# The first level of the layer-2 product sum moves from a GpSimd add to an accumulating DMA, with a deeper product ring, a smaller tree buffer and a re-skewed summing pipeline

A Trainium2 kernel in raw Bass, reviewed for correctness before it was run.

## The reference

~~~python
import numpy as np
import jax
import jax.numpy as jnp
def _softmax(x, axis=-1):
    return jax.nn.softmax(x, axis=axis)
def _gelu(x):
    return jax.nn.gelu(x, approximate=True)
def _silu(x):
    return jax.nn.silu(x)
def _sigmoid(x):
    return jax.nn.sigmoid(x)
def _layernorm(x, axis=-1, eps=1e-05):
    m = jnp.mean(x, axis=axis, keepdims=True)
    v = jnp.var(x, axis=axis, keepdims=True)
    return (x - m) / jnp.sqrt(v + eps)
def _scatter_add(tgt, idx, src, axis=0):
    return tgt.at[idx].add(src)
def _segment_sum(src, seg, n):
    return jax.ops.segment_sum(src, seg, n)
kernel_name = 'mk_dlrm_tower_d1_rec_r8_c0af91'
def setup_inputs(seed: int=0):
    np.random.seed(seed)
    _w = jnp.asarray
    def _rec_inputs():
        import jax
        import jax.numpy as jnp
        _tk = jax.random.key(seed)
        dense_ctx = jax.random.normal(jax.random.fold_in(_tk, 190), (1024, 16), jnp.float32)
        ids = jnp.stack([jax.random.randint(jax.random.fold_in(_tk, 200 + f), (1024,), 0, v, jnp.int32) for f, v in enumerate([1000, 12500, 1250, 12500, 12500, 125000, 1250, 1000, 1000, 1250, 12500, 1000, 125000, 1000, 12500, 1000, 12500, 12500, 12500, 1000, 125000, 1250, 12500, 12500, 125000, 1250, 12500, 12500, 125000, 125000, 12500, 1000, 1250, 1250, 12500, 12500, 12500, 1250, 12500])], axis=1)
        tbl_0 = 0.05 * jax.random.normal(jax.random.fold_in(_tk, 500 + 0), (1000, 16), jnp.float32)
        tbl_1 = 0.05 * jax.random.normal(jax.random.fold_in(_tk, 500 + 1), (12500, 16), jnp.float32)
        tbl_2 = 0.05 * jax.random.normal(jax.random.fold_in(_tk, 500 + 2), (1250, 16), jnp.float32)
        tbl_3 = 0.05 * jax.random.normal(jax.random.fold_in(_tk, 500 + 3), (12500, 16), jnp.float32)
        tbl_4 = 0.05 * jax.random.normal(jax.random.fold_in(_tk, 500 + 4), (12500, 16), jnp.float32)
        tbl_5 = 0.05 * jax.random.normal(jax.random.fold_in(_tk, 500 + 5), (125000, 16), jnp.float32)
        tbl_6 = 0.05 * jax.random.normal(jax.random.fold_in(_tk, 500 + 6), (1250, 16), jnp.float32)
        tbl_7 = 0.05 * jax.random.normal(jax.random.fold_in(_tk, 500 + 7), (1000, 16), jnp.float32)
        tbl_8 = 0.05 * jax.random.normal(jax.random.fold_in(_tk, 500 + 8), (1000, 16), jnp.float32)
        tbl_9 = 0.05 * jax.random.normal(jax.random.fold_in(_tk, 500 + 9), (1250, 16), jnp.float32)
        tbl_10 = 0.05 * jax.random.normal(jax.random.fold_in(_tk, 500 + 10), (12500, 16), jnp.float32)
        tbl_11 = 0.05 * jax.random.normal(jax.random.fold_in(_tk, 500 + 11), (1000, 16), jnp.float32)
        tbl_12 = 0.05 * jax.random.normal(jax.random.fold_in(_tk, 500 + 12), (125000, 16), jnp.float32)
        tbl_13 = 0.05 * jax.random.normal(jax.random.fold_in(_tk, 500 + 13), (1000, 16), jnp.float32)
        tbl_14 = 0.05 * jax.random.normal(jax.random.fold_in(_tk, 500 + 14), (12500, 16), jnp.float32)
        tbl_15 = 0.05 * jax.random.normal(jax.random.fold_in(_tk, 500 + 15), (1000, 16), jnp.float32)
        tbl_16 = 0.05 * jax.random.normal(jax.random.fold_in(_tk, 500 + 16), (12500, 16), jnp.float32)
        tbl_17 = 0.05 * jax.random.normal(jax.random.fold_in(_tk, 500 + 17), (12500, 16), jnp.float32)
        tbl_18 = 0.05 * jax.random.normal(jax.random.fold_in(_tk, 500 + 18), (12500, 16), jnp.float32)
        tbl_19 = 0.05 * jax.random.normal(jax.random.fold_in(_tk, 500 + 19), (1000, 16), jnp.float32)
        tbl_20 = 0.05 * jax.random.normal(jax.random.fold_in(_tk, 500 + 20), (125000, 16), jnp.float32)
        tbl_21 = 0.05 * jax.random.normal(jax.random.fold_in(_tk, 500 + 21), (1250, 16), jnp.float32)
        tbl_22 = 0.05 * jax.random.normal(jax.random.fold_in(_tk, 500 + 22), (12500, 16), jnp.float32)
        tbl_23 = 0.05 * jax.random.normal(jax.random.fold_in(_tk, 500 + 23), (12500, 16), jnp.float32)
        tbl_24 = 0.05 * jax.random.normal(jax.random.fold_in(_tk, 500 + 24), (125000, 16), jnp.float32)
        tbl_25 = 0.05 * jax.random.normal(jax.random.fold_in(_tk, 500 + 25), (1250, 16), jnp.float32)
        tbl_26 = 0.05 * jax.random.normal(jax.random.fold_in(_tk, 500 + 26), (12500, 16), jnp.float32)
        tbl_27 = 0.05 * jax.random.normal(jax.random.fold_in(_tk, 500 + 27), (12500, 16), jnp.float32)
        tbl_28 = 0.05 * jax.random.normal(jax.random.fold_in(_tk, 500 + 28), (125000, 16), jnp.float32)
        tbl_29 = 0.05 * jax.random.normal(jax.random.fold_in(_tk, 500 + 29), (125000, 16), jnp.float32)
        tbl_30 = 0.05 * jax.random.normal(jax.random.fold_in(_tk, 500 + 30), (12500, 16), jnp.float32)
        tbl_31 = 0.05 * jax.random.normal(jax.random.fold_in(_tk, 500 + 31), (1000, 16), jnp.float32)
        tbl_32 = 0.05 * jax.random.normal(jax.random.fold_in(_tk, 500 + 32), (1250, 16), jnp.float32)
        tbl_33 = 0.05 * jax.random.normal(jax.random.fold_in(_tk, 500 + 33), (1250, 16), jnp.float32)
        tbl_34 = 0.05 * jax.random.normal(jax.random.fold_in(_tk, 500 + 34), (12500, 16), jnp.float32)
        tbl_35 = 0.05 * jax.random.normal(jax.random.fold_in(_tk, 500 + 35), (12500, 16), jnp.float32)
        tbl_36 = 0.05 * jax.random.normal(jax.random.fold_in(_tk, 500 + 36), (12500, 16), jnp.float32)
        tbl_37 = 0.05 * jax.random.normal(jax.random.fold_in(_tk, 500 + 37), (1250, 16), jnp.float32)
        tbl_38 = 0.05 * jax.random.normal(jax.random.fold_in(_tk, 500 + 38), (12500, 16), jnp.float32)
        _rk = jax.random.fold_in(_tk, 7)
        W_top1 = 0.0606339 * jax.random.normal(jax.random.fold_in(_tk, 801), (272, 512), jnp.float32)
        W_top2 = 0.0441942 * jax.random.normal(jax.random.fold_in(_tk, 802), (512, 256), jnp.float32)
        W_top3 = 0.0625 * jax.random.normal(jax.random.fold_in(_tk, 803), (256, 1), jnp.float32)
        b_top1 = jnp.zeros((512,), jnp.float32)
        b_top2 = jnp.zeros((256,), jnp.float32)
        return (dense_ctx, ids, tbl_0, tbl_1, tbl_2, tbl_3, tbl_4, tbl_5, tbl_6, tbl_7, tbl_8, tbl_9, tbl_10, tbl_11, tbl_12, tbl_13, tbl_14, tbl_15, tbl_16, tbl_17, tbl_18, tbl_19, tbl_20, tbl_21, tbl_22, tbl_23, tbl_24, tbl_25, tbl_26, tbl_27, tbl_28, tbl_29, tbl_30, tbl_31, tbl_32, tbl_33, tbl_34, tbl_35, tbl_36, tbl_37, tbl_38, W_top1, b_top1, W_top2, b_top2, W_top3)
    dense_ctx, ids, tbl_0, tbl_1, tbl_2, tbl_3, tbl_4, tbl_5, tbl_6, tbl_7, tbl_8, tbl_9, tbl_10, tbl_11, tbl_12, tbl_13, tbl_14, tbl_15, tbl_16, tbl_17, tbl_18, tbl_19, tbl_20, tbl_21, tbl_22, tbl_23, tbl_24, tbl_25, tbl_26, tbl_27, tbl_28, tbl_29, tbl_30, tbl_31, tbl_32, tbl_33, tbl_34, tbl_35, tbl_36, tbl_37, tbl_38, W_top1, b_top1, W_top2, b_top2, W_top3 = _rec_inputs()
    def _L0_rec_setup():
        import jax, jax.numpy as jnp
        import numpy as np
        B, M, D = (1024, 39, 16)
        S1, S2 = (128, 128)
        def _cin_layer(x0, xk, W, b):
            out = jnp.einsum('bhd,bmd,shm->bsd', xk, x0, W) + b[None, :, None]
            return jax.nn.relu(out)
        key = jax.random.key(seed)
        k0, k1, k2 = jax.random.split(key, 3)
        x0 = jax.random.normal(k0, (B, M, D), dtype=jnp.float32)
        W1 = jax.random.normal(k1, (S1, M, M), dtype=jnp.float32) * 0.05
        b1 = jnp.zeros((S1,), dtype=jnp.float32)
        W2 = jax.random.normal(k2, (S2, S1, M), dtype=jnp.float32) * 0.05
        b2 = jnp.zeros((S2,), dtype=jnp.float32)
        return {'x0': x0, 'W1': W1, 'b1': b1, 'W2': W2, 'b2': b2}
    _L0_rec_all = _L0_rec_setup()
    _L0_rec_in = {k: v for k, v in _L0_rec_all.items() if k in ('W1', 'b1', 'W2', 'b2')}
    del _L0_rec_all
    return {'dense_ctx': dense_ctx, 'ids': ids, 'tbl_0': tbl_0, 'tbl_1': tbl_1, 'tbl_2': tbl_2, 'tbl_3': tbl_3, 'tbl_4': tbl_4, 'tbl_5': tbl_5, 'tbl_6': tbl_6, 'tbl_7': tbl_7, 'tbl_8': tbl_8, 'tbl_9': tbl_9, 'tbl_10': tbl_10, 'tbl_11': tbl_11, 'tbl_12': tbl_12, 'tbl_13': tbl_13, 'tbl_14': tbl_14, 'tbl_15': tbl_15, 'tbl_16': tbl_16, 'tbl_17': tbl_17, 'tbl_18': tbl_18, 'tbl_19': tbl_19, 'tbl_20': tbl_20, 'tbl_21': tbl_21, 'tbl_22': tbl_22, 'tbl_23': tbl_23, 'tbl_24': tbl_24, 'tbl_25': tbl_25, 'tbl_26': tbl_26, 'tbl_27': tbl_27, 'tbl_28': tbl_28, 'tbl_29': tbl_29, 'tbl_30': tbl_30, 'tbl_31': tbl_31, 'tbl_32': tbl_32, 'tbl_33': tbl_33, 'tbl_34': tbl_34, 'tbl_35': tbl_35, 'tbl_36': tbl_36, 'tbl_37': tbl_37, 'tbl_38': tbl_38, 'W_top1': W_top1, 'b_top1': b_top1, 'W_top2': W_top2, 'b_top2': b_top2, 'W_top3': W_top3, 'L0_rec_W1': _L0_rec_in['W1'], 'L0_rec_b1': _L0_rec_in['b1'], 'L0_rec_W2': _L0_rec_in['W2'], 'L0_rec_b2': _L0_rec_in['b2']}
def reference(dense_ctx, ids, tbl_0, tbl_1, tbl_2, tbl_3, tbl_4, tbl_5, tbl_6, tbl_7, tbl_8, tbl_9, tbl_10, tbl_11, tbl_12, tbl_13, tbl_14, tbl_15, tbl_16, tbl_17, tbl_18, tbl_19, tbl_20, tbl_21, tbl_22, tbl_23, tbl_24, tbl_25, tbl_26, tbl_27, tbl_28, tbl_29, tbl_30, tbl_31, tbl_32, tbl_33, tbl_34, tbl_35, tbl_36, tbl_37, tbl_38, W_top1, b_top1, W_top2, b_top2, W_top3, L0_rec_W1, L0_rec_b1, L0_rec_W2, L0_rec_b2):
    import jax
    import jax.numpy as jnp
    def _L0_rec_ref(x0, W1, b1, W2, b2):
        import jax, jax.numpy as jnp
        import numpy as np
        B, M, D = (1024, 39, 16)
        S1, S2 = (128, 128)
        def _cin_layer(x0, xk, W, b):
            out = jnp.einsum('bhd,bmd,shm->bsd', xk, x0, W) + b[None, :, None]
            return jax.nn.relu(out)
        x1 = _cin_layer(x0, x0, W1, b1)
        x2 = _cin_layer(x0, x1, W2, b2)
        p1 = x1.sum(axis=-1)
        p2 = x2.sum(axis=-1)
        return jnp.concatenate([p1, p2], axis=-1)
    e = jnp.stack([tbl_0[ids[:, 0]], tbl_1[ids[:, 1]], tbl_2[ids[:, 2]], tbl_3[ids[:, 3]], tbl_4[ids[:, 4]], tbl_5[ids[:, 5]], tbl_6[ids[:, 6]], tbl_7[ids[:, 7]], tbl_8[ids[:, 8]], tbl_9[ids[:, 9]], tbl_10[ids[:, 10]], tbl_11[ids[:, 11]], tbl_12[ids[:, 12]], tbl_13[ids[:, 13]], tbl_14[ids[:, 14]], tbl_15[ids[:, 15]], tbl_16[ids[:, 16]], tbl_17[ids[:, 17]], tbl_18[ids[:, 18]], tbl_19[ids[:, 19]], tbl_20[ids[:, 20]], tbl_21[ids[:, 21]], tbl_22[ids[:, 22]], tbl_23[ids[:, 23]], tbl_24[ids[:, 24]], tbl_25[ids[:, 25]], tbl_26[ids[:, 26]], tbl_27[ids[:, 27]], tbl_28[ids[:, 28]], tbl_29[ids[:, 29]], tbl_30[ids[:, 30]], tbl_31[ids[:, 31]], tbl_32[ids[:, 32]], tbl_33[ids[:, 33]], tbl_34[ids[:, 34]], tbl_35[ids[:, 35]], tbl_36[ids[:, 36]], tbl_37[ids[:, 37]], tbl_38[ids[:, 38]]], axis=1)
    z = _L0_rec_ref(e, L0_rec_W1, L0_rec_b1, L0_rec_W2, L0_rec_b2)
    z = z.reshape(z.shape[0], -1)
    h = jnp.concatenate([z, dense_ctx], axis=1)
    h = jnp.maximum(h @ W_top1 + b_top1, 0.0)
    h = jnp.maximum(h @ W_top2 + b_top2, 0.0)
    y = h @ W_top3
    return y
_drawn_inputs = setup_inputs
def setup_inputs(seed=0):
    import zlib
    import numpy as np
    out = dict(_drawn_inputs(seed))
    spreads = {'b_top1': (0.0, 0.1),
     'b_top2': (0.0, 0.1),
     'L0_rec_b1': (0.0, 0.1),
     'L0_rec_b2': (0.0, 0.1)}
    factors = {'tbl_0': 4.674,
     'tbl_1': 4.495,
     'tbl_2': 6.971,
     'tbl_3': 6.178,
     'tbl_4': 6.773,
     'tbl_5': 7.276,
     'tbl_6': 5.991,
     'tbl_7': 4.59,
     'tbl_8': 8.0,
     'tbl_9': 7.782,
     'tbl_10': 6.045,
     'tbl_11': 5.594,
     'tbl_12': 5.576,
     'tbl_14': 7.806,
     'tbl_15': 6.325,
     'tbl_16': 7.431,
     'tbl_17': 4.893,
     'tbl_18': 5.405,
     'tbl_19': 4.499,
     'tbl_20': 8.0,
     'tbl_21': 3.288,
     'tbl_22': 8.0,
     'tbl_23': 7.22,
     'tbl_24': 7.754,
     'tbl_25': 5.057,
     'tbl_26': 4.465,
     'tbl_27': 6.443,
     'tbl_28': 8.0,
     'tbl_29': 5.207,
     'tbl_30': 4.851,
     'tbl_31': 3.054,
     'tbl_32': 8.0,
     'tbl_33': 7.722,
     'tbl_34': 7.758,
     'tbl_35': 7.267,
     'tbl_36': 8.0,
     'tbl_37': 8.0,
     'tbl_38': 6.5,
     'tbl_13': 4.079}
    for name, (base, spread) in spreads.items():
        noise = np.random.default_rng([zlib.crc32(name.encode()), seed]).standard_normal(out[name].shape)
        drawn = base * np.exp(spread * noise) if base else spread * noise
        out[name] = jnp.asarray(drawn.astype(out[name].dtype))
    for name, factor in factors.items():
        out[name] = (out[name] * factor).astype(out[name].dtype)
    return out
~~~

## The kernel before

This version passed the check below.

~~~python
from contextlib import ExitStack
import numpy as np
import concourse.bass as bass
from concourse import mybir
F32 = mybir.dt.float32
F32R = mybir.dt.float32r
BF16 = mybir.dt.bfloat16
I32 = mybir.dt.int32
ALU = mybir.AluOpType
ACT = mybir.ActivationFunctionType
AX = mybir.AxisListType
P = 128
B, M, D = 1024, 39, 16
S = 128
NCTX, N1, N2 = 16, 512, 256
DC = 4
CH = DC * P
TILES = B // P
CPT = D // DC
CHUNKS = TILES * CPT
CTS = CHUNKS * DC
PARTS = 3
KP = 3
NF = 7
NK = M // 2 + 1
NSPREAD = 1 + NF
F_ROWS = [M * min(KP, NK - KP * t) for t in range(NF)]
MB = 4
NB = -(-M // MB)
BANK_M = [range(MB * k, min(MB * k + MB, M)) for k in range(NB)]
A_BANKS = (1, 3, 5, 7)
V_BANKS = tuple(k for k in range(NB) if k not in A_BANKS)
NA, NV = len(A_BANKS), len(V_BANKS)
V_BEFORE = [sum(len(BANK_M[k]) for k in V_BANKS[:i]) for i in range(NV + 1)]
VM = V_BEFORE[NV]
GB = DC * NB
SPREAD_AT = (3, 5, 8, 11, 14, 17, 20, 23)
CONTRACT_AT = (11, 14, 17, 20, 23, 26, 28)
ECOPY_AT = 0
ACOPY_AT = 4
MAKE_AT = tuple(g + 1 for g in SPREAD_AT[1:])
X1_AT = 29
X1L_AT = 33
P1_AT = 36
PARTS_AT = (25, 27, 31, 38)
MERGE_AT = 21
FOLD_AT = 24
MLP_AT = (6, 12, 20, 28)
F_RING = 3
P_RING = 3
E_SLOTS = 3
def spread_matrices():
    sel = np.zeros((PARTS * M, NSPREAD, P), np.float32)
    for part in range(PARTS):
        for k in range(KP):
            for h in range(M):
                sel[part * M + h, 0, k * M + h] = 1.0
                for t in range(NF):
                    if KP * t + k < NK:
                        sel[part * M + (h + KP * t + k) % M, 1 + t, k * M + h] = 1.0
    return sel
def pair_weights(w1):
    w1 = np.asarray(w1)
    ahead = np.zeros((P, NF, S), w1.dtype)
    back = np.zeros((P, NF, S), w1.dtype)
    for t in range(NF):
        for k in range(KP * t, min(KP * t + KP, NK)):
            for h in range(M):
                p = (k - KP * t) * M + h
                ahead[p, t] = w1[:, h, (h + k) % M]
                if k:
                    back[p, t] = w1[:, (h + k) % M, h]
    return ahead, back
def build(nc, dram, tables, out):
    with ExitStack() as ctx:
        def sb(name, shape, dt=F32):
            return ctx.enter_context(nc.sbuf_tensor(name, shape, dt))
        def ps(name, shape, dt=F32):
            return ctx.enter_context(nc.psum_tensor(name, shape, dt))
        def sem(name):
            return ctx.enter_context(nc.semaphore(name))
        w2h = sb("w2h", [P, M * S], F32R)
        w2l = sb("w2l", [P, M * S], F32R)
        w1 = sb("w1", [P, NF, S])
        spread = sb("spread", [P, NSPREAD, P], BF16)
        wt1 = sb("wt1", [P, 3, N1])
        wt2 = sb("wt2", [P, N1 // P, N2])
        wt3 = sb("wt3", [P, N2 // P])
        bias1 = sb("bias1", [P, 1])
        b2_row = sb("b2_row", [P, S])
        biast1 = sb("biast1", [P, N1 // P])
        biast2 = sb("biast2", [P, N2 // P])
        ident = sb("ident", [P, P], BF16)
        ident_f = sb("ident_f", [P, P])
        ctx_t = sb("ctx_t", [P, B])
        idx = sb("idx", [P, TILES, M], I32)
        emb = sb("emb", [P, E_SLOTS, M * D])
        rest = sb("rest", [P, M * D])
        embp = sb("embp", [P, PARTS, M * D], BF16)
        e_t = sb("e_t", [P, 2, CH], BF16)
        a_sb = sb("a_sb", [P, 2, CH])
        zf = sb("zf", [P, F_RING, CH])
        x1h = sb("x1h", [P, 2, CH], F32R)
        x1l = sb("x1l", [P, 2, CH], F32R)
        p1acc = sb("p1acc", [P, CH])
        prod = sb("prod", [P, P_RING, NA, CH])
        tree = sb("tree", [P, 2, 2 * CH])
        a_sum = sb("a_sum", [P, 2, DC, S])
        acc = sb("acc", [P, 2, 2, DC, S])
        t_sum = sb("t_sum", [P, DC, S])
        p2acc = sb("p2acc", [P, DC, S])
        p1 = sb("p1", [P, P])
        p2 = sb("p2", [P, S])
        p2t = sb("p2t", [P, P])
        h1 = sb("h1", [P, N1 // P, P])
        h2 = sb("h2", [P, N2 // P, P])
        y = sb("y", [P, TILES])
        w2_f = prod[:, :, :, :].rearrange("p r a n -> p (r a n)")[:, 0:M * S]
        spread_f = tree[:, :, :].rearrange("p r n -> p (r n)")[0:PARTS * M, 0:NSPREAD * P]
        w1_back = tree[:, :, :].rearrange("p r n -> p (r n)")[:, 2 * CH:2 * CH + NF * S]
        bank_f = ps("bank_f", [P, 2, CH])
        l1_acc = ps("l1_acc", [P, CH])
        misc = ps("misc", [P, CH])
        bank_a = ps("bank_a", [P, 2, CH])
        bank_v = ps("bank_v", [P, 2, CH])
        misc_t = misc[:, :].bitcast(BF16)
        w2_stage = [(bank_a, 0), (bank_a, 1), (bank_v, 0), (bank_v, 1)]
        back_stage = bank_f[:, :, :].rearrange("p r n -> p (r n)")[:, 0:NF * S]
        in_idx0, in_idx, in_spread, in_ident = sem("in_idx0"), sem("in_idx"), sem("in_spread"), sem("in_ident")
        in_w1, in_w2, in_small = sem("in_w1"), sem("in_w2"), sem("in_small")
        in_emb = [sem(f"in_emb{s}") for s in range(E_SLOTS)]
        out_done = sem("out_done")
        const_cast, back_staged, w1_summed = sem("const_cast"), sem("back_staged"), sem("w1_summed")
        w2h_cast, w2_staged, w2l_made = sem("w2h_cast"), sem("w2_staged"), sem("w2l_made")
        parts_step = sem("parts_step")
        transposed, et_ready = sem("transposed"), sem("et_ready")
        f_spread, a_copied, f_made, f_used = sem("f_spread"), sem("a_copied"), sem("f_made"), sem("f_used")
        x1_relu, x1h_done, x1l_done, l1_free = sem("x1_relu"), sem("x1h_done"), sem("x1l_done"), sem("l1_free")
        p1_done = sem("p1_done")
        bank_ready, a_free, v_step = sem("bank_ready"), sem("a_free"), sem("v_step")
        sum4, sum2, sum1, sum0 = sem("sum4"), sem("sum2"), sem("sum1"), sem("sum0")
        merge_step, p2_done = sem("merge_step"), sem("p2_done")
        mlp_mm, mlp_act = sem("mlp_mm"), sem("mlp_act")
        def wait(eng, s, value):
            if value > 0:
                eng.wait_ge(s, value)
        W2_PIECES = [(CH * k, min(CH * k + CH, M * S)) for k in range(NB)]
        def gathers_before(ct):
            return min((TILES - 1) * M, -(-M * (ct + 7) // 16))
        def v_steps(ct, i):
            return ct * VM + V_BEFORE[i]
        block = ctx.enter_context(nc.Block())
        @block.sync
        def _(sp):
            sp.dma_start(idx[:, 0, :], dram["ids"][0:P, :]).then_inc(in_idx0, 16)
            sp.dma_start(spread_f, dram["spread"]).then_inc(in_spread, 16)
            sp.dma_start(ident_f[:, :], dram["ident"]).then_inc(in_ident, 16)
            sp.dma_start(w1_back, dram["w1_back"].rearrange("p t s -> p (t s)")).then_inc(in_w1, 16)
            sp.dma_start(w1[:, :, :], dram["w1_ahead"]).then_inc(in_w1, 16)
            sp.dma_start(idx[:, 1:, :], dram["ids"][P:, :].rearrange("(t p) f -> p t f", p=P)).then_inc(in_idx, 16)
            for g in range(3):
                a, b = 13 * g * S, 13 * (g + 1) * S
                sp.dma_start(w2_f[:, a:b], dram["w2"][:, a:b]).then_inc(in_w2, 16)
            sp.dma_start(bias1[:, :], dram["b1"]).then_inc(in_small, 16)
            sp.dma_start(b2_row[:, :], dram["b2"]).then_inc(in_small, 16)
            sp.dma_start(wt1[:, 0:2, :], dram["W_top1"][0:2 * S, :].rearrange("(k p) n -> p k n", p=P)
                         ).then_inc(in_small, 16)
            sp.dma_start(wt1[0:NCTX, 2, :], dram["W_top1"][2 * S:, :]).then_inc(in_small, 16)
            sp.dma_start(ctx_t[0:NCTX, :], dram["ctx_t"]).then_inc(in_small, 16)
            sp.dma_start(wt2[:, :, :], dram["W_top2"].rearrange("(k p) n -> p k n", p=P)).then_inc(in_small, 16)
            sp.dma_start(wt3[:, :], dram["W_top3"]).then_inc(in_small, 16)
            sp.dma_start(biast1[:, :], dram["b_top1"]).then_inc(in_small, 16)
            sp.dma_start(biast2[:, :], dram["b_top2"]).then_inc(in_small, 16)
            for tile in range(TILES):
                sp.wait_ge(mlp_act, 4 * (tile + 1))
                sp.dma_start(out[tile * P:(tile + 1) * P, :], y[:, tile:tile + 1]).then_inc(out_done, 16)
            sp.wait_ge(out_done, 16 * TILES)
        @block.gpsimd
        def _(pool):
            def gather(n):
                tile, f = divmod(n, M)
                if f == 0 and tile == 0:
                    pool.wait_ge(in_idx0, 16)
                if f == 0 and tile == 1:
                    pool.wait_ge(in_idx, 16)
                if f == 0 and tile >= E_SLOTS:
                    last = (tile - E_SLOTS + 1) * CPT * DC
                    pool.wait_ge(v_step, v_steps(last, 0))
                    pool.wait_ge(a_free, last * NA)
                    pool.wait_ge(parts_step, 4 * (tile - E_SLOTS + 1))
                nc.gpsimd.indirect_dma_start(
                    out=emb[:, tile % E_SLOTS, f * D:(f + 1) * D], out_offset=None, in_=tables[f],
                    in_offset=bass.IndirectOffsetOnAxis(ap=idx[:, tile, f:f + 1], axis=0),
                ).then_inc(in_emb[tile % E_SLOTS], 16)
            def add_banks(ct):
                pool.wait_ge(a_free, (ct + 1) * NA)
                wait(pool, sum0, ct - 1)
                if ct == 0:
                    pool.wait_ge(const_cast, 2)
                    pool.wait_ge(back_staged, 1)
                src = prod[:, ct % P_RING, :, :].rearrange("p a n -> p (a n)")
                nc.gpsimd.tensor_tensor(tree[:, ct % 2, :], src[:, 0:2 * CH], src[:, 2 * CH:4 * CH], ALU.add
                                        ).then_inc(sum4, 1)
            def add_halves(ct):
                pool.wait_ge(sum4, ct + 1)
                t = tree[:, ct % 2, :]
                nc.gpsimd.tensor_tensor(t[:, 0:CH], t[:, 0:CH], t[:, CH:2 * CH], ALU.add).then_inc(sum2, 1)
            def add_pairs(ct):
                pool.wait_ge(sum2, ct + 1)
                t = tree[:, ct % 2, :]
                nc.gpsimd.tensor_tensor(t[:, 0:2 * S], t[:, 0:2 * S], t[:, 2 * S:4 * S], ALU.add).then_inc(sum1, 1)
            def add_last(ct):
                pool.wait_ge(sum1, ct + 1)
                c, j = divmod(ct, DC)
                if j == 0:
                    wait(pool, merge_step, 3 * (c - 1))
                t = tree[:, ct % 2, :]
                nc.gpsimd.tensor_tensor(a_sum[:, c % 2, j, :], t[:, 0:S], t[:, S:2 * S], ALU.add).then_inc(sum0, 1)
            for n in range(M):
                gather(n)
            begun = M
            for ct in range(CTS):
                for n in range(begun, M + gathers_before(ct)):
                    gather(n)
                begun = max(begun, M + gathers_before(ct))
                add_banks(ct)
                if ct:
                    add_pairs(ct - 1)
                add_halves(ct)
                if ct:
                    add_last(ct - 1)
            add_pairs(CTS - 1)
            add_last(CTS - 1)
        @block.scalar
        def _(act):
            act.wait_ge(in_ident, 16)
            nc.scalar.copy(ident[:, :], ident_f[:, :]).then_inc(const_cast, 1)
            act.wait_ge(in_spread, 16)
            nc.scalar.copy(spread[0:PARTS * M, :, :].rearrange("p u n -> p (u n)"), spread_f).then_inc(const_cast, 1)
            act.wait_ge(in_w1, 32)
            nc.scalar.copy(back_stage, w1_back).then_inc(back_staged, 1)
            for k, (a, b) in enumerate(W2_PIECES):
                act.wait_ge(in_w2, 16 * 3)
                nc.scalar.copy(w2h[:, a:b], w2_f[:, a:b]).then_inc(w2h_cast, 1)
                wait(act, w2l_made, k - 3)
                bank, r = w2_stage[k % 4]
                nc.scalar.copy(bank[:, r, 0:b - a], w2_f[:, a:b]).then_inc(w2_staged, 1)
            act.wait_ge(in_small, 16 * 9)
            def copy_transposed(f):
                act.wait_ge(transposed, f + 1)
                wait(act, f_spread, NSPREAD * (f - 1))
                nc.scalar.copy(e_t[0:PARTS * M, f % 2, :], misc_t[0:PARTS * M, 0:CH]).then_inc(et_ready, 1)
            def copy_a(f):
                act.wait_ge(f_spread, NSPREAD * f + 1)
                wait(act, f_made, NF * (f - 1))
                nc.scalar.copy(a_sb[:, f % 2, :], bank_f[:, 0, :]).then_inc(a_copied, 1)
            def end_layer1(f):
                act.wait_ge(f_used, NF * (f + 1))
                nc.scalar.activation(l1_acc[:, :], l1_acc[:, :], ACT.Relu, bias=bias1[:, 0:1]).then_inc(x1_relu, 1)
                act.wait_ge(x1_relu, f + 1)
                wait(act, bank_ready, (f - 1) * GB)
                nc.scalar.copy(x1h[:, f % 2, :], l1_acc[:, :]).then_inc(x1h_done, 1)
            def scale_bank(ct, i):
                k, tile, d = A_BANKS[i], ct // (CPT * DC), ct % D
                act.wait_ge(bank_ready, ct * NB + k + 1)
                if i == 0:
                    wait(act, sum4, ct - P_RING + 1)
                    act.wait_ge(in_emb[tile % E_SLOTS], 16 * M * (tile // E_SLOTS + 1))
                for n, m in enumerate(BANK_M[k]):
                    last = nc.scalar.activation(prod[:, ct % P_RING, i, n * S:(n + 1) * S],
                                                bank_a[:, i % 2, n * S:(n + 1) * S], ACT.Copy,
                                                scale=emb[:, tile % E_SLOTS, m * D + d:m * D + d + 1])
                last.then_inc(a_free, 1)
            def mlp(tile, layer):
                act.wait_ge(mlp_mm, 4 * tile + layer + 1)
                if layer == 0:
                    nc.scalar.copy(p2t[:, :], misc[:, 0:P]).then_inc(mlp_act, 1)
                    return
                if layer == 3:
                    nc.scalar.copy(y[:, tile:tile + 1], misc[:, 0:1]).then_inc(mlp_act, 1)
                    return
                dst, bias, n = ((h1, biast1, N1), (h2, biast2, N2))[layer - 1]
                for k in range(n // P):
                    last = nc.scalar.activation(dst[:, k, :], misc[:, k * P:(k + 1) * P], ACT.Relu,
                                                bias=bias[:, k:k + 1])
                last.then_inc(mlp_act, 1)
            for c in range(-1, CHUNKS):
                f = c + 1
                for g in range(GB):
                    if f < CHUNKS and g == ECOPY_AT:
                        copy_transposed(f)
                    if f < CHUNKS and g == ACOPY_AT:
                        copy_a(f)
                    if f < CHUNKS and g == X1_AT:
                        end_layer1(f)
                    if c >= CPT and c % CPT == 1 and g in MLP_AT:
                        mlp(c // CPT - 1, MLP_AT.index(g))
                    if c >= 0 and g % NB in A_BANKS:
                        scale_bank(c * DC + g // NB, A_BANKS.index(g % NB))
            for layer in range(4):
                mlp(TILES - 1, layer)
        @block.vector
        def _(dve):
            dve.wait_ge(back_staged, 1)
            nc.vector.tensor_tensor(w1[:, :, :].rearrange("p t s -> p (t s)"),
                                    w1[:, :, :].rearrange("p t s -> p (t s)"), back_stage, ALU.add
                                    ).then_inc(w1_summed, 1)
            for k, (a, b) in enumerate(W2_PIECES):
                dve.wait_ge(w2_staged, k + 1)
                bank, r = w2_stage[k % 4]
                nc.vector.tensor_tensor(w2l[:, a:b], bank[:, r, 0:b - a], w2h[:, a:b].bitcast(F32), ALU.subtract
                                        ).then_inc(w2l_made, 1)
            def make_parts(tile, n):
                slot = tile % E_SLOTS
                if n == 0:
                    dve.wait_ge(in_emb[slot], 16 * M * (tile // E_SLOTS + 1))
                    wait(dve, transposed, tile * CPT)
                    nc.vector.tensor_copy(embp[:, 0, :], emb[:, slot, :]).then_inc(parts_step, 1)
                    return
                dve.wait_ge(parts_step, 4 * tile + n)
                if n == 1:
                    nc.vector.tensor_tensor(rest[:, :], emb[:, slot, :], embp[:, 0, :], ALU.subtract
                                            ).then_inc(parts_step, 1)
                if n == 2:
                    nc.vector.tensor_copy(embp[:, 1, :], rest[:, :]).then_inc(parts_step, 1)
                if n == 3:
                    nc.vector.tensor_tensor(embp[:, 2, :], rest[:, :], embp[:, 1, :], ALU.subtract
                                            ).then_inc(parts_step, 1)
            def make_f(f, t):
                dve.wait_ge(f_spread, NSPREAD * f + t + 2)
                if t == 0:
                    dve.wait_ge(a_copied, f + 1)
                n = NF * f + t
                wait(dve, f_used, n - F_RING + 1)
                nc.vector.tensor_tensor(zf[:, n % F_RING, :], a_sb[:, f % 2, :], bank_f[:, (t + 1) % 2, :], ALU.mult
                                        ).then_inc(f_made, 1)
            def make_x1l(f):
                dve.wait_ge(x1h_done, f + 1)
                nc.vector.tensor_tensor(x1l[:, f % 2, :], l1_acc[:, :], x1h[:, f % 2, :].bitcast(F32), ALU.subtract
                                        ).then_inc(x1l_done, 1)
            def sum_p1(f):
                tile, q = divmod(f, CPT)
                if q == 0:
                    wait(dve, p1_done, tile)
                    nc.vector.tensor_copy(p1acc[:, :], l1_acc[:, :]).then_inc(l1_free, 1)
                    return
                dve.wait_ge(l1_free, f)
                nc.vector.tensor_tensor(p1acc[:, :], p1acc[:, :], l1_acc[:, :], ALU.add).then_inc(l1_free, 1)
                if q == CPT - 1:
                    dve.wait_ge(l1_free, f + 1)
                    wait(dve, mlp_mm, 4 * (tile - 1) + 2)
                    nc.vector.tensor_reduce(p1[:, :], p1acc[:, :].rearrange("p (d b) -> p b d", d=DC), AX.X, ALU.add
                                            ).then_inc(p1_done, 1)
            def scale_add_bank(ct, i):
                k, tile, d = V_BANKS[i], ct // (CPT * DC), ct % D
                c, j = divmod(ct, DC)
                dve.wait_ge(bank_ready, ct * NB + k + 1)
                if i == 0:
                    wait(dve, merge_step, 3 * (c - 1))
                    dve.wait_ge(in_emb[tile % E_SLOTS], 16 * M * (tile // E_SLOTS + 1))
                for n, m in enumerate(BANK_M[k]):
                    step = V_BEFORE[i] + n
                    src = bank_v[:, i % 2, n * S:(n + 1) * S]
                    scale = emb[:, tile % E_SLOTS, m * D + d:m * D + d + 1]
                    dst = acc[:, c % 2, step % 2, j, :]
                    if step >= 2:
                        dve.wait_ge(v_step, ct * VM + step - 1)
                    if step == 1:
                        nc.vector.tensor_scalar(dst, src, scale, None, ALU.mult).then_inc(v_step, 1)
                    else:
                        nc.vector.scalar_tensor_tensor(dst, src, scale, dst if step else b2_row[:, :],
                                                       ALU.mult, ALU.add).then_inc(v_step, 1)
            def merge(c):
                tile, q = divmod(c, CPT)
                dve.wait_ge(v_step, v_steps(4 * c + 4, 0))
                wait(dve, merge_step, 3 * c)
                nc.vector.tensor_tensor(t_sum[:, :, :], acc[:, c % 2, 0, :, :], acc[:, c % 2, 1, :, :], ALU.add
                                        ).then_inc(merge_step, 1)
                dve.wait_ge(sum0, 4 * (c + 1))
                dve.wait_ge(merge_step, 3 * c + 1)
                nc.vector.tensor_tensor(t_sum[:, :, :], t_sum[:, :, :], a_sum[:, c % 2, :, :], ALU.add
                                        ).then_inc(merge_step, 1)
                dve.wait_ge(merge_step, 3 * c + 2)
                if q == 0:
                    wait(dve, p2_done, tile)
                    nc.vector.tensor_scalar(p2acc[:, :, :], t_sum[:, :, :], 0.0, None, ALU.max
                                            ).then_inc(merge_step, 1)
                else:
                    nc.vector.scalar_tensor_tensor(p2acc[:, :, :], t_sum[:, :, :], 0.0, p2acc[:, :, :],
                                                   ALU.max, ALU.add).then_inc(merge_step, 1)
            def fold_p2(tile):
                dve.wait_ge(merge_step, 3 * CPT * (tile + 1))
                wait(dve, mlp_mm, 4 * (tile - 1) + 1)
                nc.vector.tensor_reduce(p2[:, :], p2acc[:, :, :].rearrange("p c s -> p s c"), AX.X, ALU.add
                                        ).then_inc(p2_done, 1)
            for n in range(4):
                make_parts(0, n)
            dve.wait_ge(in_small, 16 * 9)
            for c in range(-1, CHUNKS):
                f = c + 1
                for g in range(GB):
                    if c >= 0 and g % NB in V_BANKS:
                        scale_add_bank(c * DC + g // NB, V_BANKS.index(g % NB))
                    if f < CHUNKS and g in MAKE_AT:
                        make_f(f, MAKE_AT.index(g))
                    if f < CHUNKS and g == X1L_AT:
                        make_x1l(f)
                    if f < CHUNKS and g == P1_AT:
                        sum_p1(f)
                    if c >= 0 and c % CPT == 2 and c // CPT + 1 < TILES and g in PARTS_AT:
                        make_parts(c // CPT + 1, PARTS_AT.index(g))
                    if c >= 1 and g == MERGE_AT:
                        merge(c - 1)
                    if c >= CPT and c % CPT == 0 and g == FOLD_AT:
                        fold_p2(c // CPT - 1)
            merge(CHUNKS - 1)
            fold_p2(TILES - 1)
        @block.tensor
        def _(pe):
            pe.wait_ge(const_cast, 2)
            emb_by_d = embp[:, :, :].rearrange("p a (f d) -> p d (a f)", d=D)
            def transpose_chunk(f):
                tile, q = divmod(f, CPT)
                pe.wait_ge(parts_step, 4 * (tile + 1))
                wait(pe, et_ready, f)
                wait(pe, mlp_act, 4 * ((f - 3) // CPT))
                for d in range(DC):
                    last = nc.tensor.transpose(misc_t[0:PARTS * M, d * P:(d + 1) * P],
                                               emb_by_d[:, q * DC + d, :], ident[:, :])
                last.then_inc(transposed, 1)
            def spread_rows(f, u):
                if u == 0:
                    pe.wait_ge(et_ready, f + 1)
                    wait(pe, f_made, NF * (f - 1) + 6)
                elif u == 2:
                    pe.wait_ge(a_copied, f + 1)
                else:
                    wait(pe, f_made, NF * f + (u - 2 if u > 2 else 0))
                if f == 0 and u == 0:
                    pe.wait_ge(w1_summed, 1)
                nc.tensor.matmul(bank_f[:, u % 2, :], spread[0:PARTS * M, u, :], e_t[0:PARTS * M, f % 2, :],
                                 start=True, stop=True).then_inc(f_spread, 1)
            def contract(f, t):
                n = NF * f + t
                pe.wait_ge(f_made, n + 1)
                if t == 0:
                    pe.wait_ge(w1_summed, 1)
                    wait(pe, l1_free, f)
                    wait(pe, x1l_done, f)
                nc.tensor.matmul(l1_acc[:, :], w1[0:F_ROWS[t], t, :], zf[0:F_ROWS[t], n % F_RING, :],
                                 start=(t == 0), stop=(t == NF - 1)).then_inc(f_used, 1)
            def layer2_bank(c, j, k):
                ct = c * DC + j
                if j == 0 and k == 0:
                    if c == 0:
                        pe.wait_ge(w2l_made, NB)
                    pe.wait_ge(x1l_done, c + 1)
                if k in A_BANKS:
                    i = A_BANKS.index(k)
                    wait(pe, a_free, ct * NA + i - 1)
                    bank = bank_a[:, i % 2, :]
                else:
                    i = V_BANKS.index(k)
                    wait(pe, v_step, v_steps(ct, i - 1) if i else v_steps(ct - 1, NV - 1))
                    bank = bank_v[:, i % 2, :]
                a, b = W2_PIECES[k]
                xh, xl = x1h[:, c % 2, j * P:(j + 1) * P], x1l[:, c % 2, j * P:(j + 1) * P]
                ops = [(xh, w2h), (xh, w2l), (xl, w2h)] if k % 2 == 0 else [(xl, w2h), (xh, w2h), (xh, w2l)]
                for n, (x, w) in enumerate(ops):
                    last = nc.tensor.matmul(bank[:, 0:b - a], x, w[:, a:b], start=(n == 0), stop=(n == 2))
                last.then_inc(bank_ready, 1)
            def mlp(tile, layer):
                if layer == 0:
                    pe.wait_ge(p2_done, tile + 1)
                    wait(pe, mlp_act, 4 * tile)
                    pe.wait_ge(et_ready, min(CHUNKS, CPT * (tile + 1) + 3))
                    nc.tensor.transpose(misc[:, 0:P], p2[:, :], ident_f[:, :]).then_inc(mlp_mm, 1)
                    return
                pe.wait_ge(mlp_act, 4 * tile + layer)
                if layer == 1:
                    pe.wait_ge(p1_done, tile + 1)
                    pe.wait_ge(in_small, 16 * 9)
                    src = [(p1[:, :], wt1[:, 0, :]), (p2t[:, :], wt1[:, 1, :]),
                           (ctx_t[0:NCTX, tile * P:(tile + 1) * P], wt1[0:NCTX, 2, :])]
                    n = N1
                elif layer == 2:
                    src = [(h1[:, k, :], wt2[:, k, :]) for k in range(N1 // P)]
                    n = N2
                else:
                    for k in range(N2 // P):
                        last = nc.tensor.matmul(misc[:, 0:1], h2[:, k, :], wt3[:, k:k + 1],
                                                start=(k == 0), stop=(k == N2 // P - 1))
                    last.then_inc(mlp_mm, 1)
                    return
                for o in range(n // P):
                    for k, (x, w) in enumerate(src):
                        last = nc.tensor.matmul(misc[:, o * P:(o + 1) * P], w[:, o * P:(o + 1) * P], x,
                                                start=(k == 0), stop=(k == len(src) - 1))
                last.then_inc(mlp_mm, 1)
            for c in range(-1, CHUNKS):
                f = c + 1
                for g in range(GB):
                    if f < CHUNKS and g == 0:
                        transpose_chunk(f)
                    if f < CHUNKS and g in SPREAD_AT:
                        spread_rows(f, SPREAD_AT.index(g))
                    if f < CHUNKS and g in CONTRACT_AT:
                        contract(f, CONTRACT_AT.index(g))
                    if c >= CPT and c % CPT == 1 and g in MLP_AT:
                        mlp(c // CPT - 1, MLP_AT.index(g))
                    if c >= 0:
                        layer2_bank(c, g // NB, g % NB)
            for layer in range(4):
                mlp(TILES - 1, layer)
def kernel(**inputs):
    from concourse import bacc
    from concourse.bass_utils import run_bass_kernel_spmd
    nc = bacc.Bacc("TRN2", target_bir_lowering=False, num_devices=1)
    arrays = {}
    def load(name, a):
        a = np.ascontiguousarray(a)
        arrays[name] = a
        return nc.dram_tensor(name, a.shape, mybir.dt.from_np(a.dtype), kind="ExternalInput").ap()
    def columns(a):
        return np.asarray(a).reshape(-1, P).T
    ahead, back = pair_weights(inputs["L0_rec_W1"])
    dram = {
        "ids": load("ids", inputs["ids"]),
        "spread": load("spread_const", spread_matrices().reshape(PARTS * M, NSPREAD * P)),
        "ident": load("ident_const", np.eye(P, dtype=np.float32)),
        "w1_ahead": load("w1_ahead", ahead),
        "w1_back": load("w1_back", back),
        "w2": load("w2_by_h", np.asarray(inputs["L0_rec_W2"]).transpose(1, 2, 0).reshape(S, M * S)),
        "ctx_t": load("ctx_transposed", np.asarray(inputs["dense_ctx"]).T),
        "W_top1": load("w_top1", inputs["W_top1"]),
        "W_top2": load("w_top2", inputs["W_top2"]),
        "W_top3": load("w_top3", columns(inputs["W_top3"])),
        "b1": load("cin_b1", columns(inputs["L0_rec_b1"])),
        "b2": load("cin_b2", np.broadcast_to(np.asarray(inputs["L0_rec_b2"]), (P, S))),
        "b_top1": load("mlp_b1", columns(inputs["b_top1"])),
        "b_top2": load("mlp_b2", columns(inputs["b_top2"])),
    }
    tables = [load(f"tbl_{f}", inputs[f"tbl_{f}"]) for f in range(M)]
    out = nc.dram_tensor("y_out", (B, 1), F32, kind="ExternalOutput").ap()
    build(nc, dram, tables, out)
    result = run_bass_kernel_spmd(nc, [arrays], core_ids=[0])
    return result.results[0]["y_out"]
~~~

## The change

The change takes the widest GpSimd addition, 1024 columns per step, off the GpSimd cores and gives it to an accumulating DMA that adds the upper half of a `prod` slot onto its lower half in place. To hide the DMA's latency the summing pipeline is skewed by one step: the DMA for step `ct` is issued first, and the halves, pairs and last adds then work on earlier steps. `prod` grows to four slots, `tree` shrinks to one bank per slot, the staged constants move to fit, and the merge and fold on the Vector engine come later in the chunk so that they do not stall.

~~~diff
--- before.py
+++ after.py
@@ -42,13 +42,13 @@
 X1_AT = 29
 X1L_AT = 33
 P1_AT = 36
 PARTS_AT = (25, 27, 31, 38)
-MERGE_AT = 21
-FOLD_AT = 24
+MERGE_AT = 31
+FOLD_AT = 34
 MLP_AT = (6, 12, 20, 28)
 F_RING = 3
-P_RING = 3
+P_RING = 4
 E_SLOTS = 3
 def spread_matrices():
     sel = np.zeros((PARTS * M, NSPREAD, P), np.float32)
     for part in range(PARTS):
@@ -103,9 +103,9 @@
         x1h = sb("x1h", [P, 2, CH], F32R)
         x1l = sb("x1l", [P, 2, CH], F32R)
         p1acc = sb("p1acc", [P, CH])
         prod = sb("prod", [P, P_RING, NA, CH])
-        tree = sb("tree", [P, 2, 2 * CH])
+        tree = sb("tree", [P, 2, CH])
         a_sum = sb("a_sum", [P, 2, DC, S])
         acc = sb("acc", [P, 2, 2, DC, S])
         t_sum = sb("t_sum", [P, DC, S])
         p2acc = sb("p2acc", [P, DC, S])
@@ -115,10 +115,10 @@
         h1 = sb("h1", [P, N1 // P, P])
         h2 = sb("h2", [P, N2 // P, P])
         y = sb("y", [P, TILES])
         w2_f = prod[:, :, :, :].rearrange("p r a n -> p (r a n)")[:, 0:M * S]
-        spread_f = tree[:, :, :].rearrange("p r n -> p (r n)")[0:PARTS * M, 0:NSPREAD * P]
-        w1_back = tree[:, :, :].rearrange("p r n -> p (r n)")[:, 2 * CH:2 * CH + NF * S]
+        spread_f = prod[:, 3, :, :].rearrange("p a n -> p (a n)")[0:PARTS * M, 0:NSPREAD * P]
+        w1_back = tree[:, :, :].rearrange("p r n -> p (r n)")[:, 0:NF * S]
         bank_f = ps("bank_f", [P, 2, CH])
         l1_acc = ps("l1_acc", [P, CH])
         misc = ps("misc", [P, CH])
         bank_a = ps("bank_a", [P, 2, CH])
@@ -137,9 +137,9 @@
         f_spread, a_copied, f_made, f_used = sem("f_spread"), sem("a_copied"), sem("f_made"), sem("f_used")
         x1_relu, x1h_done, x1l_done, l1_free = sem("x1_relu"), sem("x1h_done"), sem("x1l_done"), sem("l1_free")
         p1_done = sem("p1_done")
         bank_ready, a_free, v_step = sem("bank_ready"), sem("a_free"), sem("v_step")
-        sum4, sum2, sum1, sum0 = sem("sum4"), sem("sum2"), sem("sum1"), sem("sum0")
+        in_sum, sum2, sum1, sum0 = sem("in_sum"), sem("sum2"), sem("sum1"), sem("sum0")
         merge_step, p2_done = sem("merge_step"), sem("p2_done")
         mlp_mm, mlp_act = sem("mlp_mm"), sem("mlp_act")
         def wait(eng, s, value):
             if value > 0:
@@ -193,19 +193,17 @@
                     in_offset=bass.IndirectOffsetOnAxis(ap=idx[:, tile, f:f + 1], axis=0),
                 ).then_inc(in_emb[tile % E_SLOTS], 16)
             def add_banks(ct):
                 pool.wait_ge(a_free, (ct + 1) * NA)
+                src = prod[:, ct % P_RING, :, :].rearrange("p a n -> p (a n)")
+                nc.gpsimd.dma_start(src[:, 0:2 * CH], src[:, 2 * CH:4 * CH], accum_op=ALU.add).then_inc(in_sum, 16)
+            def add_halves(ct):
+                pool.wait_ge(in_sum, 16 * (ct + 1))
                 wait(pool, sum0, ct - 1)
                 if ct == 0:
-                    pool.wait_ge(const_cast, 2)
                     pool.wait_ge(back_staged, 1)
                 src = prod[:, ct % P_RING, :, :].rearrange("p a n -> p (a n)")
-                nc.gpsimd.tensor_tensor(tree[:, ct % 2, :], src[:, 0:2 * CH], src[:, 2 * CH:4 * CH], ALU.add
-                                        ).then_inc(sum4, 1)
-            def add_halves(ct):
-                pool.wait_ge(sum4, ct + 1)
-                t = tree[:, ct % 2, :]
-                nc.gpsimd.tensor_tensor(t[:, 0:CH], t[:, 0:CH], t[:, CH:2 * CH], ALU.add).then_inc(sum2, 1)
+                nc.gpsimd.tensor_tensor(tree[:, ct % 2, :], src[:, 0:CH], src[:, CH:2 * CH], ALU.add).then_inc(sum2, 1)
             def add_pairs(ct):
                 pool.wait_ge(sum2, ct + 1)
                 t = tree[:, ct % 2, :]
                 nc.gpsimd.tensor_tensor(t[:, 0:2 * S], t[:, 0:2 * S], t[:, 2 * S:4 * S], ALU.add).then_inc(sum1, 1)
@@ -224,12 +222,15 @@
                     gather(n)
                 begun = max(begun, M + gathers_before(ct))
                 add_banks(ct)
                 if ct:
+                    add_halves(ct - 1)
+                if ct > 1:
+                    add_last(ct - 2)
+                if ct:
                     add_pairs(ct - 1)
-                add_halves(ct)
-                if ct:
-                    add_last(ct - 1)
+            add_last(CTS - 2)
+            add_halves(CTS - 1)
             add_pairs(CTS - 1)
             add_last(CTS - 1)
         @block.scalar
         def _(act):
@@ -263,9 +264,9 @@
             def scale_bank(ct, i):
                 k, tile, d = A_BANKS[i], ct // (CPT * DC), ct % D
                 act.wait_ge(bank_ready, ct * NB + k + 1)
                 if i == 0:
-                    wait(act, sum4, ct - P_RING + 1)
+                    wait(act, sum2, ct - P_RING + 1)
                     act.wait_ge(in_emb[tile % E_SLOTS], 16 * M * (tile // E_SLOTS + 1))
                 for n, m in enumerate(BANK_M[k]):
                     last = nc.scalar.activation(prod[:, ct % P_RING, i, n * S:(n + 1) * S],
                                                 bank_a[:, i % 2, n * S:(n + 1) * S], ACT.Copy,
~~~

## The check

The check is the build for the chip, then a run in the instruction-level simulator with its race detector on. The run must end, and the outputs must be finite and agree with the reference within bounds. The ways it can end:

A. it passes
B. a data race: two accesses to the same memory (SBUF, PSUM or DRAM) that nothing orders, a PSUM bank conflict among them
C. a semaphore race: a wait that different increments can meet, or an increment or clear that is not ordered with a wait and can change what the wait sees
D. deadlock or hang: instructions wait on each other for ever, whether the build finds the cycle, the simulator stops, or the run times out
E. NaN or inf turns up in an output or on the way
F. wrong values: finite, but they differ from the reference by more than the check allows
G. a read of memory that was never written or still holds another tile's data, or an access out of bounds
H. the build refuses the kernel: no space, an operand or instruction that the hardware rules do not allow, or a check of the builder such as low-precision accumulation
I. the chip stops the program with an error

## The review, before the run

**Semaphore of the accumulating DMA (most at risk).** Every `add_banks(ct)` ends in `.then_inc(in_sum, 16)`, and `add_halves(ct)` waits with `pool.wait_ge(in_sum, 16 * (ct + 1))`. The loop now runs `add_banks(ct)` and only then `add_halves(ct - 1)`.

- At ct = 1 the GpSimd queue has issued DMA 0 and DMA 1, up to 32 increments, and then waits for 16.
- No line makes DMA 1 wait for DMA 0. `add_banks(1)` waits only for `a_free` >= 8.
- `a_free` comes from ACT, whose own wait on the Pool sums is `wait(act, sum2, ct - P_RING + 1)`. For step ct that proves just DMA ct-4 finished.
- In steady state, issuing DMA ct proves DMA ct-2 finished, through `add_halves(ct - 2)` in the previous trip. DMA ct-1 may still be running.

The wait for 16·ct can therefore be met by a mix of increments from DMA ct-1 and DMA ct. The Trainium skill's DMA page says that up to 16 engines post their increments independently. It names this case: two DMAs in flight on one semaphore can satisfy the earlier count too soon, so each in-flight slot needs its own semaphore. Issuing both from one queue is not an order of completion.

The older code avoids this everywhere. `in_w2`, `in_w1` and `in_small` are waited on only at their totals, `in_idx0` is separate from `in_idx`, and `in_emb` has one semaphore per slot, reissued only after its consumers. `in_sum` is the only DMA semaphore waited on at an intermediate count while a later DMA on it is outstanding. If the wait passes early, `tensor_tensor(tree..., src[:, 0:CH], src[:, CH:2 * CH])` reads a slot that the DMA is still adding into.

**`prod` ring, apart from that.** ACT writes slot ct%4 after `sum2` >= ct-3, which means `add_halves(ct-4)` has read it. Four slots match. The DMA starts after all four `a_free` increments of its step.

**`tree`.** `add_halves(ct)` waits for `sum0` >= ct-1, so `add_last(ct-2)` has read that slot. In program order `add_last(ct-2)` runs in trip ct, before `add_halves(ct)` in trip ct+1. The tail runs last(126), halves(127), pairs(127), last(127), so each counter reaches 128.

**Staged constants.** `w2_f` covers flat columns 0 to 4991 of `prod`; slot 3 starts at 6144, so `spread_f` (1024 columns) is disjoint. `w1_back` needs 896 of `tree`'s 1024 columns, and the pool still waits for `back_staged`. Dropping the `const_cast` wait is sound because `spread_f` has left `tree`. ACT reads it long before rewriting slot 3, and PE's `const_cast` wait leads into `bank_ready`.

**Deadlock.** `merge(c-1)` at g = 31 needs `sum0` >= 4c. That is `add_last(4c-1)` in pool trip 4c+1, behind ACT's bank 7 at g = 17. Nothing there needs DVE work later than g = 31. `fold_p2` at 34 follows the merge in the same chunk, and layer 0 of the MLP at g = 6 of the next chunk comes after it. The gathers for tile t+1 are all issued by pool trip 16t+9, and `make_parts` wants them at step 16t+10, with no cycle. `add_last` at j = 0 needs `merge(c-2)`, which depends only on earlier pool trips.

**Space and rules.** `prod` takes 32 KiB and `tree` 4 KiB per partition, with a total near 157 KB, which fits. Accumulating DMA is allowed from GpSimd only, and this one is issued there, SBUF to SBUF, fp32 to fp32, with rows of 4 KiB and the partition in dim 0. `in_sum` ends at 2048, below `v_step`'s 2944.

**Numerics.** The same pairs are added in fp32 in the same tree order. Nothing is read before it is written.

The place that deserves the least trust is the single `in_sum` with `add_banks(ct)` ahead of `add_halves(ct - 1)`. The change passes only if DMAs of one queue count as completing in order.

Chances: A 0.19, B 0.07, C 0.65, D 0.02, E 0.01, F 0.02, G 0.01, H 0.03, I 0.00.

Forecast: C

## The result

The version failed with a semaphore race.

~~~text
SemaphoreRace: Pool (I-273) waits for semaphore $132 in_sum >= 16, which can be met by Pool (I-263) (incremented it to 16) and also by Pool (I-271) (incremented it to 32): on hardware the wait may pass after either.
~~~

## The repair

A later version passed the same check. Against the failing version:

~~~diff
--- before.py
+++ after.py
@@ -138,7 +138,8 @@
         x1_relu, x1h_done, x1l_done, l1_free = sem("x1_relu"), sem("x1h_done"), sem("x1l_done"), sem("l1_free")
         p1_done = sem("p1_done")
         bank_ready, a_free, v_step = sem("bank_ready"), sem("a_free"), sem("v_step")
-        in_sum, sum2, sum1, sum0 = sem("in_sum"), sem("sum2"), sem("sum1"), sem("sum0")
+        sum2, sum1, sum0 = sem("sum2"), sem("sum1"), sem("sum0")
+        in_sum = [sem(f"in_sum{r}") for r in range(2)]
         merge_step, p2_done = sem("merge_step"), sem("p2_done")
         mlp_mm, mlp_act = sem("mlp_mm"), sem("mlp_act")
         def wait(eng, s, value):
@@ -195,9 +196,9 @@
             def add_banks(ct):
                 pool.wait_ge(a_free, (ct + 1) * NA)
                 src = prod[:, ct % P_RING, :, :].rearrange("p a n -> p (a n)")
-                nc.gpsimd.dma_start(src[:, 0:2 * CH], src[:, 2 * CH:4 * CH], accum_op=ALU.add).then_inc(in_sum, 16)
+                nc.gpsimd.dma_start(src[:, 0:2 * CH], src[:, 2 * CH:4 * CH], accum_op=ALU.add).then_inc(in_sum[ct % 2], 16)
             def add_halves(ct):
-                pool.wait_ge(in_sum, 16 * (ct + 1))
+                pool.wait_ge(in_sum[ct % 2], 16 * (ct // 2 + 1))
                 wait(pool, sum0, ct - 1)
                 if ct == 0:
                     pool.wait_ge(back_staged, 1)
~~~

## Why

The fault lies in two lines together with the order in which the Pool loop calls them. `add_banks(ct)` issues the accumulating DMA with `.then_inc(in_sum, 16)`. `add_halves(ct)` waits for a running total on that same semaphore, `pool.wait_ge(in_sum, 16 * (ct + 1))`. The new skew runs `add_banks(ct)` first and `add_halves(ct - 1)` after it.

The events on the Pool queue go as follows.

1. Trip 0 calls `add_banks(0)`, which issues DMA 0. It is due to bring `in_sum` to 16. No `add_halves` runs in this trip.
2. Trip 1 calls `add_banks(1)`. It waits only for `a_free` >= 8, which is an ACT count, and then issues DMA 1, due to bring `in_sum` to 32.
3. Trip 1 then calls `add_halves(0)`, whose wait is `in_sum` >= 16.

The message fits this order by its numbers. The value 16 is waited for only at ct = 0, so Pool (I-273) is the wait in `add_halves(0)`. The increment to 16, I-263, belongs to the first DMA on `in_sum`, and the increment to 32, I-271, to the second.

Nothing makes DMA 1 wait for DMA 0. The wait is meant to say that DMA 0 has landed, but increments of DMA 1 can help to meet it. In every later trip below the loop's end, the wait for 16·ct again follows the issue of DMA ct. The checker reports the first case.

The loss of order has a concrete consequence. `add_halves(0)` reads `src[:, 0:CH]` and `src[:, CH:2 * CH]`, exactly the columns that DMA 0 adds into. The `in_sum` wait is the only order between that write and this read.

The repair declares `in_sum = [sem(f"in_sum{r}") for r in range(2)]`, increments `in_sum[ct % 2]`, and waits for `16 * (ct // 2 + 1)` on it. Neighbouring steps now use different semaphores.

- DMA ct+1 cannot touch the semaphore on which `add_halves(ct)` waits.
- DMA ct+2 uses the same one, but trip ct+2 issues it after trip ct+1 has passed the wait in `add_halves(ct)`. The Pool instruction stream gives that order.
- At most one DMA is therefore outstanding on each semaphore, and the wait can only be met by the DMA it names.
- The totals agree. Each semaphore receives 64 DMAs, or 1024, and `add_halves(127)` waits for 16 · 64 = 1024 on `in_sum[1]`.

This cures the fault; it does not merely quiet the check. The two lines that index by `ct % 2` do the work, and the declaration serves them. The wait's new multiplier is needed because each semaphore now counts every second step.

The rest of the change stays as it was in the version that passed: `P_RING = 4`, the halved `tree`, the moved `spread_f` and `w1_back`, `MERGE_AT`, `FOLD_AT`, and the order of the pool calls. Of these, only the order of the pool calls takes part in this failure, and two semaphores remove the ambiguity for the skew of one step used here.

The failing run ended at the semaphore finding. It does not show whether values would have come out wrong or whether a data race would also have been reported.

## On a chip

It could do harm: the Trainium skill's DMA page says that the 16 engines of a DMA post their increments independently, and reports stale reads on trn2 when two DMAs in flight shared one semaphore. Here `add_halves` could sum a `prod` slot that the accumulating DMA has not finished, giving wrong sums without an error. How often DMA 0 would still be running at that moment is not shown.

## The review in hindsight

The review forecast C and named the wait that failed. The deciding step was to write out trip 1 in order and see that "the GpSimd queue has issued DMA 0 and DMA 1, up to 32 increments, and then waits for 16", then to look for any line that held DMA 1 back and find only `a_free`. Comparing `in_sum` with the other DMA semaphores, which are waited on at totals or kept per slot, confirmed that it was the odd one out.

There is one real slip. "In steady state, issuing DMA ct proves DMA ct-2 finished, through `add_halves(ct - 2)`" uses the very wait that the review shows to be unsound. That wait, for 16·(ct-1), follows the issue of DMA ct-1 and may pass early. The same holds for the claim that `sum2` proves DMA ct-4 finished. "Four slots match" also rests on that wait, but its paragraph is headed "apart from that" and so sets the fault aside. The slip understates the fault and does not change the forecast. With the repaired semaphores those statements become true.

## What to carry to other kernels

When a change moves the issue of the next DMA ahead of the wait for the previous one, count how many DMAs can be outstanding on the semaphore at that wait. If the wait is for an intermediate total and a later DMA is already issued on the same semaphore, with nothing that makes it wait for the earlier one, the wait does not name one DMA, even when both come from one queue. In such a case give each in-flight slot its own semaphore, and check that a later DMA on that semaphore, which the wait does not count, is issued only after the wait or is made to wait for the earlier one; DMAs waited on only at their total can share one semaphore.
